# A change to a kernel

A Trainium2 kernel in raw Bass. Each change is traced through the code before it is run; then its result is given, and at the end why.

## The inputs

From the reference program:

~~~python
kernel_name = 'mk_hybrid_d1_jaxref_r8_27f811'
~~~

The reference program's inputs, by name, type and shape:

~~~text
L0_attn_a_x: float32 [8, 256, 128]
L0_attn_a_w_in_g: float32 [384, 128]
L0_attn_a_b_in_g: float32 [384]
L0_attn_a_w_out_g: float32 [128, 128]
L0_attn_a_b_out_g: float32 [128]
L0_attn_a_w_in_l: float32 [384, 128]
L0_attn_a_b_in_l: float32 [384]
L0_attn_a_w_out_l: float32 [128, 128]
L0_attn_a_b_out_l: float32 [128]
L0_attn_a_w_f: float32 [128, 256]
L0_attn_a_b_f: float32 [128]
L0_attn_b_w_qkv: float32 [128, 512]
L0_attn_b_b_qkv: float32 [512]
L0_attn_b_w_g: float32 [128, 256]
L0_attn_b_b_g: float32 [256]
L0_attn_b_w_p: float32 [256, 128]
L0_attn_b_b_p: float32 [128]
L0_ffn_cn_w1: float32 [128, 128]
L0_ffn_cn_b1: float32 [128]
L0_ffn_cn_w2: float32 [128, 64]
L0_ffn_cn_b2: float32 [64]
L0_ffn_cn_w3: float32 [64, 32]
L0_ffn_cn_b3: float32 [32]
L0_ffn_cn_w4: float32 [32, 1]
L0_ffn_cn_b4: float32 [1]
L0_ffn_gc_w1: float32 [128, 64]
L0_ffn_gc_b1: float32 [64]
L0_ffn_gc_w2: float32 [64, 32]
L0_ffn_gc_b2: float32 [32]
L0_ffn_gc_w3: float32 [32, 1]
L0_ffn_gc_b3: float32 [1]
L0_ffn_adaptive_range: float32 [1]
~~~

## The kernel

This version passes the check below. Parts that the changes do not touch are left out, as marked.

~~~python
from contextlib import ExitStack
import concourse.bass as bass
from concourse import mybir
F32 = mybir.dt.float32
F32R = mybir.dt.float32r
ALU = mybir.AluOpType
ACT = mybir.ActivationFunctionType
AX_X = mybir.AxisListType.X
P = 128
BATCH, SEQ, E = 8, 256, 128
TOK = BATCH * SEQ
TILES = TOK // P
UT = 512
UNITS = TOK // UT
TPU = UT // P
EPS = 1e-5
AH, AD = 16, 8
AG, AJ = 4, 4
# ... lines 19 to 21 left out
RH, RK, RV = 8, 16, 32
def columns(spec):
    at, out = 0, {}
    for name, width in spec:
# ... lines 26 to 28 left out
W_ATT, W_ATT_N = columns([
# ... lines 30 to 40 left out
class Chain:
    def __init__(self, eng, sem):
        self.eng, self.sem, self.n = eng, sem, 0
    def after(self, ins):
        self.n += 1
        ins.then_inc(self.sem, 1)
        self.eng.wait_ge(self.sem, self.n)
def layernorm_buffers(nc, ctx):
    sb = lambda name, shape: ctx.enter_context(nc.sbuf_tensor(f"ln_{name}", shape, F32))
    return {"xn": sb("xn", [P, TILES, E]), "xt": sb("xt", [P, TOK]), "stats": sb("stats", [P, TILES, 6]),
            "mv": sb("mv", [P, TILES, 2]), "std": sb("std", [P, TILES]), "rstd": sb("rstd", [P, TILES]),
            "shift": sb("shift", [P, TILES]),
            "eps": sb("eps", [P, 1])}
class LayerNorm:
    def __init__(self, nc, ctx, mem, tag):
        def sem(name):
            return ctx.enter_context(nc.semaphore(f"{tag}_{name}"))
        self.nc, self.x_res, self.bank = nc, mem["x_res"], None
        self.ident = mem["const"][:, CONST["ident"][0]:CONST["ident"][0] + P]
        ln = mem["ln"]
        self.xn, self.xt, self.stats, self.mv = ln["xn"], ln["xt"], ln["stats"], ln["mv"]
        self.std, self.rstd, self.shift, self.eps = ln["std"], ln["rstd"], ln["shift"], ln["eps"]
# ... lines 63 to 67 left out
        self.xt_ready = sem("xt_ready")
# ... lines 69 to 84 left out
    def normalise(self, act, u):
        act.wait_ge(self.rstd_ready, u + 1)
        for i in range(TPU * u, TPU * (u + 1)):
            self.nc.scalar.activation(self.xn[:, i, :], self.x_res[:, i, :], ACT.Identity,
                                      scale=self.rstd[:, i:i + 1], bias=self.shift[:, i:i + 1]
# ... lines 90 to 108 left out
    def copy(self, act, u):
        act.wait_ge(self.turned, u + 1)
        self.nc.scalar.copy(self.xt[:, UT * u:UT * (u + 1)], self.bank(u)[:, :]).then_inc(self.xt_ready, 1)
KINDS = "lg"
A_UNITS = 2 * UNITS
BATCHES = TOK // SEQ
HALVES = 2 * BATCHES
HT = UT // 2
EARLY = ("proj",)
def unit_of(v):
    return 2 * (v // 4) + v % 2
# ... lines 120 to 187 stand in the diff
        def ps(name, shape):
            return ctx.enter_context(nc.psum_tensor(name, shape, F32))
# ... lines 190 to 199 stand in the diff
        ml = sb("a_ml", [P, 2 * AJ, 2, AG], F32R)
        mrow = sb("a_mrow", [32, HT], F32R)
        o_raw = sb("a_o_raw", [P, 2, UT])
        o_val = sb("a_o_val", [P, UT])
        den = sb("a_den", [P, AH * UT // P])
        rec = sb("a_rec", [P, AH * UT // P])
        o_rec = sb("a_o_rec", [P, UT])
# ... lines 207 to 215 stand in the diff
        x_loaded = [sem(f"x_loaded{p}") for p in range(UNITS)]
        ident_loaded, w_loaded, w_out_loaded, aux_set = (
# ... lines 218 to 228 stand in the diff
        qk_loaded = [sem(f"qk_loaded{i}") for i in range(4)]
        v_ready = sem("v_ready")
# ... lines 231 to 237 stand in the diff
        o_stored, r_stored = sem("o_stored"), sem("r_stored")
        val_loaded, den_loaded, rec_loaded = sem("val_loaded"), sem("den_loaded"), sem("rec_loaded")
        rec_ready = sem("rec_ready")
        o_scaled = sem("o_scaled")
        x_done = sem("x_done")
        dve_chain, pool_chain = sem("a_dve_chain"), sem("a_pool_chain")
        block = ctx.enter_context(nc.Block())
        col = lambda name: slice(W_ATT[name][0], sum(W_ATT[name]))
# ... lines 246 to 251 stand in the diff
                _, u, part = key
# ... lines 253 to 267 stand in the diff
            load_x = lambda p: sp.dma_start(x_res[:, TPU * p:TPU * (p + 1), :], x_tiles[:, TPU * p:TPU * (p + 1), :]
                                            ).then_inc(x_loaded[p], 16)
            load_x(0)
            sp.dma_start(const[:, 0:P], dram["const"][:, 0:P]).then_inc(ident_loaded, 16)
            first = W_ATT["out_g"][0]
            sp.dma_start(wa[:, 0:first], dram["w_att"][:, 0:first]).then_inc(w_loaded, 16)
            for p in range(1, UNITS):
                load_x(p)
            for kind in range(2):
                for which in range(2):
                    dst = dram["parts"][kind][which].rearrange("(h r) t -> h r t", r=32)[:, 24:32, :]
                    src = dram["aux"][kind, which]
                    sp.dma_start(dst, bass.AP(src.tensor, src.offset, [[0, AH], [UT, 8], [1, UT]])
                                 ).then_inc(aux_set, 16)
            for e in events:
                if e[0] == "proj" and e[2] != "v":
                    _, u, k = e
# ... lines 285 to 291 stand in the diff
                    for part, r in zip((("hi", "lo", "hi"), ("hi", "hi", "lo"))[n], range(3)):
                        src = (hi if part == "hi" else lo)[k]
                        sp.dma_start(scratch[:, 8 * r:8 * r + 8, :], src[:, :].bitcast(F32)
                                     ).then_inc(parts_stored, 16)
                elif e[0] == "load":
                    v = e[1]
                    u, b = unit_of(v), v // 2 % 2
                    cols = slice(HT * b, HT * (b + 1))
# ... lines 300 to 316 stand in the diff
                        sp.dma_start(mem["w_rest"][:, :], dram["w_rest"]).then_inc(mem["rest_loaded"], 16)
                elif e[0] == "shift":
                    v = e[1]
# ... lines 320 to 326 stand in the diff
                    sp.wait_ge(o_evacuated, 2 * b + 2)
                    if b >= 1:
                        sp.wait_ge(val_loaded, 32 * b)
                        sp.wait_ge(den_loaded, 32 * b)
                    sp.dma_start(dram["o"].rearrange("a p t -> p a t"), o_raw[:, :, :]).then_inc(o_stored, 16)
                elif e[0] == "o_load":
# ... lines 333 to 336 left out
                    o, part = dram["o"].tensor, UT // 8
                    for dst, at, rows in ((den[0:96, :], 24 * UT, [[32 * UT, AJ], [UT, 3], [1, UT]]),
                                          (den[96:P, :], (P + 27) * UT, [[32 * UT, AJ], [part, 8], [1, part]])):
                        sp.dma_start(dst, bass.AP(o, at, rows)).then_inc(den_loaded, 16)
                    for dst, at, n in ((o_val[0:96, :], 0, 24), (o_val[96:P, :], P * UT, 8)):
                        sp.dma_start(dst, bass.AP(o, at, [[32 * UT, AJ], [UT, n], [1, UT]])).then_inc(val_loaded, 16)
                elif e[0] == "r_store":
# ... lines 344 to 347 left out
                    sp.dma_start(dram["r"], rec[:, :]).then_inc(r_stored, 16)
                elif e[0] == "r_load":
                    b = e[1]
                    sp.wait_ge(r_stored, 16 * (b + 1))
                    sp.dma_start(o_rec[:, :], bass.AP(dram["r"].tensor, 0, [[UT, AH], [0, 8], [1, UT]])
                                 ).then_inc(rec_loaded, 16)
# ... lines 354 to 361 stand in the diff
                for g in range(AG):
                    last = nc.gpsimd.memset(vx[i][:, :, 4 * g:4 * g + 4, 24 + g], 1.0)
                last.then_inc(zeroed, 1)
            for e in events:
                if e[0] == "biases":
                    pool.wait_ge(bias_ready, 1)
                    pool.wait_ge(ln.xn_ready, TILES)
                    for i in range(TILES):
                        ins = nc.gpsimd.tensor_tensor(x_res[:, i, :], x_res[:, i, :], bias[:, :], ALU.add)
                    ins.then_inc(bias_added, 1)
                elif e[0] == "scale":
                    b = e[1]
# ... lines 374 to 386 stand in the diff
                if p == 1:
                    ln.normalise_on_vector(dve, chain, 0)
            for e in events:
                if e[0] == "normalise":
                    ln.normalise_on_vector(dve, chain, e[1])
                elif e[0] == "next_stats":
                    dve.wait_ge(x_done, 2 * e[1] + 2)
# ... lines 394 to 396 left out
                elif e[0] == "proj" and e[2] != "v":
# ... lines 398 to 402 left out
                    at = W_ATT["b_in_" + kind_of(u)][0] + (1 if k == "k" else 0)
                    nc.vector.scalar_tensor_tensor(
# ... lines 405 to 423 stand in the diff
                    nc.vector.scalar_tensor_tensor(out=ml[:, :, 1, :], in0=mx[:, :, :], scalar=-1.0,
                                                   in1=ml[:, :, 0, :].bitcast(F32), op0=ALU.mult,
                                                   op1=ALU.subtract).then_inc(ml_ready, 1)
                    dve.wait_ge(ml_ready, v + 1)
                elif e[0] == "r_store":
                    b = e[1]
                    dve.wait_ge(den_loaded, 32 * (b + 1))
                    if b >= 1:
                        dve.wait_ge(r_stored, 16 * b)
# ... lines 433 to 439 stand in the diff
        @block.scalar
        def _(act):
            act.wait_ge(eps_set, 1)
            for u in range(UNITS):
                ln.deviation(act, u)
            for e in events:
# ... lines 446 to 451 left out
                elif e[0] == "proj" and e[2] != "v":
# ... lines 453 to 459 left out
                    at = W_ATT["b_in_" + kind_of(u)][0] + (1 if k == "k" else 0)
                    nc.scalar.activation(hi[k][:, :], bank[:, :], ACT.Identity, bias=wa[:, at:at + 1]
                                         ).then_inc(hi_ready, 1)
# ... lines 463 to 471 stand in the diff
                            vx[u % 4][:, :, 4 * g:4 * g + 4, off:off + 8],
                            bank[:, :].rearrange("p (t g j d) -> p t g j d", t=TPU, g=AG, j=AJ)[:, :, g, :, :])
                    ins.then_inc(v_ready, 1)
                elif e[0] == "weights":
                    for n, k in enumerate("gl"):
                        bank = in_bank(act, ("w", k))
                        nc.scalar.copy(w_out[k][:, :], bank[:, 0:E]).then_inc(w_ready, 1)
                elif e[0] == "shift":
                    v = e[1]
                    bank = in_bank(act, e)
                    if v >= 1:
# ... lines 483 to 503 stand in the diff
            def fill(key):
                n = use[key]
# ... lines 506 to 555 stand in the diff
                if e[0] == "xt":
                    fill(e)
                    ln.turn(pe, e[1])
                elif e[0] == "next_xt":
                    fill(e)
                    ln_next.turn(pe, e[1])
                elif e[0] == "proj":
                    _, u, part = e
                    at = W_ATT["in_" + kind_of(u)][0] + E * "qkv".index(part)
                    pe.wait_ge(w_loaded, 16)
                    pe.wait_ge(ln.xt_ready, u // 2 + 1)
                    first = UT * (u // 2)
# ... lines 568 to 572 left out
                    else:
                        ins = pe.matmul(bank[:, :], wa[:, at:at + E], xt[:, first:first + UT], start=True, stop=True)
                    ins.then_inc(work_mm, 1)
                elif e[0] == "weights":
                    pe.wait_ge(w_out_loaded, 16)
                    for k in "gl":
# ... lines 579 to 607 stand in the diff
                    pe.wait_ge(ml_ready, v + 1)
                    for t in range(2):
                        src = ml[:, AJ * t:AJ * (t + 1), :, :].rearrange("p j r g -> p (j r g)").bitcast(F32)
                        ins = pe.transpose(bank[0:32, P * t:P * (t + 1)], src, ln.ident)
                    ins.then_inc(work_mm, 1)
                elif e[0] == "st":
                    scores(e[1], e[2], e[3])
                elif e[0] == "pv":
# ... lines 616 to 629 stand in the diff
    def slot(i, n, k, m):
        c, d = 2 * k, 2 * k + 1
        first, second = 0 <= n < CYCLES, 0 <= m < CYCLES
        ev = []
        ev += [("g3", k, m), ("z", c, m)] if second else []
# ... lines 635 to 640 left out
    ev = [("ab", 0), ("g1", 0, 0), ("glob", 0), ("ab", 1), ("g1", 1, 0), ("glob", 1), ("ab", 2), ("glob", 2),
# ... lines 642 to 651 left out
def coupled_stage(nc, mem, tag, out, ln, ln_next):
    events = coupled_events()
# ... lines 654 to 657 left out
    with ExitStack() as ctx:
        def sb(name, shape):
            return ctx.enter_context(nc.sbuf_tensor(f"{tag}_{name}", shape, F32))
        def ps(name, shape):
            return ctx.enter_context(nc.psum_tensor(f"{tag}_{name}", shape, F32))
        def sem(name):
            return ctx.enter_context(nc.semaphore(f"{tag}_{name}"))
# ... lines 665 to 706 left out
        x_done = sem("x_done")
# ... lines 708 to 710 left out
        if out is not None:
            @block.sync
            def _(sp):
                for u in range(UNITS):
                    sp.wait_ge(x_done, u + 1)
# ... lines 716 to 739 left out
        def _(dve):
# ... lines 741 to 749 left out
            for e in events:
# ... lines 751 to 754 left out
                elif e == ("c", 0, 0):
                    dve.wait_ge(glob_act, 3)
                    TS(k0[:, :], tg[:, :], k7[:, 0:1], 0.1, ALU.mult, ALU.add).then_inc(k0_ready, 1)
                    dve.wait_ge(k0_ready, 1)
                if e[0] == "c":
                    _, t, n = e
                    dve.wait_ge(t_ready, done[("tanh", t, n)])
                    for b in range(2):
                        cols = slice(SEQ * b, SEQ * (b + 1))
# ... lines 764 to 766 left out
                    if n < CYCLES - 1:
# ... lines 768 to 775 left out
                        TT(h_sb[t][:, :], t_sb[t][:, :], base[t][:, :], ALU.add).then_inc(h_ready, 1)
                elif e[0] == "poly":
# ... lines 778 to 789 left out
                    TT(s[:, 5, :], s[:, 1, :], s[:, 0, :], ALU.add).then_inc(ab_ready, 1)
# ... lines 791 to 800 left out
                elif e[0] == "add":
# ... lines 802 to 805 left out
                    TT(x_res[:, tiles, :], x_res[:, tiles, :], axn[:, tiles, :], ALU.add).then_inc(x_done, 1)
                elif e[0] == "stats" and ln_next is not None:
                    dve.wait_ge(x_done, e[1] + 1)
# ... lines 809 to 812 left out
        def _(act):
# ... lines 814 to 816 left out
            for e in events:
                if e[0] == "g1":
                    _, t, n = e
                    if n == 0:
# ... lines 821 to 823 left out
                        nc.scalar.copy(b_sb[t][:, :], pb[t][:, :]).then_inc(b_ready, 1)
# ... lines 825 to 831 left out
                elif e[0] == "g3":
                    _, i, n = e
                    act.wait_ge(l3_mm, done[("l3", i, n)])
                    half = slice(64 * i, 64 * i + 64)
                    gelu(g3[half, :], p3[half, :], wcol("b3")[half]).then_inc(g3_ready, 1)
                elif e[0] == "glob":
# ... lines 838 to 842 left out
                    else:
                        nc.scalar.activation(tg[:, :], pg[:, 2 * BATCH:3 * BATCH], ACT.Tanh, bias=hg3[:, 0:1],
                                             scale=0.5).then_inc(glob_act, 1)
# ... lines 846 to 852 left out
                elif e[0] == "alpha":
                    u = e[1]
                    act.wait_ge(ab_ready, u // 2 + 1)
                    for k in range(TPU):
                        n, t = TPU * u + k, TPU * (u % 2) + k
                        ins = nc.scalar.activation(axn[:, n, :], ln.xn[:, n, :], ACT.Copy,
                                                   scale=ab[u // 2][:, 4, t:t + 1])
# ... lines 860 to 866 left out
        def _(pe):
# ... lines 868 to 872 left out
            for e in events:
# ... lines 874 to 877 left out
                if e[0] == "ab":
                    t = e[1]
                    cols = slice(UT * t, UT * (t + 1))
                    pe.matmul(pa[t][:, :], wcol("c1"), ln.xt[:, cols], start=True, stop=True).then_inc(a_mm, 1)
                    if pb[t] is pg:
                        pe.wait_ge(glob_act, 3)
                    pe.matmul(pb[t][:, :], c1s[:, :], ln.xt[:, cols], start=True, stop=True).then_inc(b_mm, 1)
# ... lines 885 to 914 left out
                elif e[0] == "z":
# ... lines 916 to 918 left out
                    half = slice(64 * (t // 2), 64 * (t // 2) + 64)
# ... lines 920 to 934 left out
PROJ = ("q", "qs", "k", "ks", "v0", "v1", "g0", "g1")
HG = 2
ITEMS = [(t, hg) for t in range(TPU) for hg in range(HG)]
def retention_events():
    ev = []
    for u in range(UNITS + 1):
        after = {}
        if u > 0:
            after = {1: [("var", u - 1)], 2: [("rec", u - 1)],
# ... lines 944 to 959 left out
def retention_stage(nc, mem, ln, ln_next):
    with ExitStack() as ctx:
        def sb(name, shape):
            return ctx.enter_context(nc.sbuf_tensor(f"r_{name}", shape, F32))
        def ps(name, shape):
            return ctx.enter_context(nc.psum_tensor(f"r_{name}", shape, F32))
        def sem(name):
            return ctx.enter_context(nc.semaphore(f"r_{name}"))
# ... lines 968 to 974 left out
        qbd = [sb(f"qbd{i}", [P, RH, UT]) for i in range(2)]
        w_v, b_v = sb("w_v", [P, 2 * E]), sb("b_v", [P, 2 * E])
        val = sb("val", [P, TILES, 2 * E])
# ... lines 978 to 988 left out
        events = retention_events()
        keys = [("w_v",), ("b_v",)] + [(k, u) for u in range(UNITS) for k in PROJ]
        keys += [e for e in events if e[0] in ("kt", "u", "var", "spread", "proj", "next_xt")]
        use = {k: n for n, k in enumerate(keys)}
        mine = [key for key in keys if key[0] != "next_xt"]
        filled = {key: n + 1 for n, key in enumerate(mine)}
        ln_next.bank = lambda u: work[use[("next_xt", u)] % 3]
        centred = sem("centred")
        zeroed = sem("zeroed")
        work_mm = sem("work_mm")
# ... lines 999 to 1015 left out
        x_done = sem("x_done")
        dve_chain = sem("dve_chain")
        block = ctx.enter_context(nc.Block())
        def in_bank(eng, key):
            eng.wait_ge(work_mm, filled[key])
            return work[use[key] % 3]
        def read(key):
            kind = key[0]
# ... lines 1024 to 1034 left out
        def _(sp):
            for u in range(UNITS):
                sp.wait_ge(rot_ready, 2 * u + 1)
                if u < 2:
                    sp.wait_ge(zeroed, u + 1)
# ... lines 1040 to 1045 left out
        def _(pool):
            nc.gpsimd.memset(qbd[0][:, :, :], 0.0).then_inc(zeroed, 1)
# ... lines 1048 to 1161 left out
        def _(pe):
            def fill(key):
                if use[key] >= 3:
                    pe.wait_ge(*read(keys[use[key] - 3]))
                return work[use[key] % 3]
# ... lines 1167 to 1172 left out
            for u in range(UNITS):
                cols = slice(UT * u, UT * (u + 1))
# ... lines 1175 to 1265 left out
def build(nc, ins, out):
    parts = nc.dram_tensor("scratch_parts", (2, 2, AH * 32, UT), F32, kind="Internal").ap()
    dram = dict(ins)
    dram["parts"] = [[parts[kind, which] for which in range(2)] for kind in range(2)]
    dram["o"] = nc.dram_tensor("scratch_o", (2, P, UT), F32, kind="Internal").ap()
    dram["r"] = nc.dram_tensor("scratch_r", (P, AH * UT // P), F32, kind="Internal").ap()
    with ExitStack() as ctx:
        mem = {
            "x_res": ctx.enter_context(nc.sbuf_tensor("x_res", [P, TILES, E], F32)),
            "w_att": ctx.enter_context(nc.sbuf_tensor("w_att", [P, W_ATT_N], F32)),
            "w_rest": ctx.enter_context(nc.sbuf_tensor("w_rest", [P, W_REST_N], F32)),
            "const": ctx.enter_context(nc.sbuf_tensor("const", [P, CONST_N], F32)),
# ... lines 1278 to 1280 left out
        ln = [LayerNorm(nc, ctx, mem, f"ln{i}") for i in range(4)]
# ... lines 1282 to 1285 left out
def _constants():
# ... lines 1287 to 1296 left out
    half = E // 2
    scale_vec = (np.arange(0, E, 2, dtype=f32) + f32(0.4 * E)) / f32(1.4 * E)
    scale = scale_vec[None, :].astype(np.float64) ** (pos[:, None].astype(np.float64) / 512.0)
# ... lines 1300 to 1312 left out
        at, n = CONST[name]
# ... lines 1314 to 1332 left out
        at, n = spec[name]
# ... lines 1334 to 1336 left out
def kernel(**inputs):
# ... lines 1338 to 1344 left out
    spread = lambda v: np.broadcast_to(v[None, :], (P, v.shape[0]))
    order = np.arange(E).reshape(AG, AJ, AD)
    rows = np.concatenate([order[:3].transpose(1, 0, 2).reshape(-1), order[3].reshape(-1)])
# ... lines 1348 to 1362 left out
    for half in range(2):
# ... lines 1364 to 1378 left out
    ins = {n: nc.dram_tensor("in_" + n, v.shape, F32, kind="ExternalInput").ap() for n, v in arrays.items()}
# ... lines 1380 to 1383 left out
~~~

## The check

Each version is built for the chip and then run in the instruction-level simulator with its race detector on. The run must end, and the outputs must be finite and agree with the reference within bounds. A version can fail by a data race, a semaphore race, a deadlock, NaN or inf, wrong values, a read of memory that it has not written, or a refusal by the build. The simulator fills memory that was never written with NaN and refuses most reads of bytes that still belong to an earlier tile.

## Change 1, to the kernel above

~~~diff
--- before.py
+++ after.py
@@ -120,68 +120,71 @@
 def kind_of(v):
     return KINDS[v % 2]
 def attention_events():
-    chunks = [8 if kind_of(v) == "g" else 4 for v in range(HALVES)]
-    banks = [16 if kind_of(v) == "g" else 8 for v in range(HALVES)]
-    maxima = lambda v: [("max", v, n) for n in range(banks[v])]
+    quads = [4 if kind_of(v) == "g" else 2 for v in range(HALVES)]
     more = {}
     add = lambda v, c, *ev: more.setdefault((v, c), []).extend(ev)
     for p in range(1, UNITS):
         add(p - 1, 0, ("normalise", p), ("xt", p))
-        for n, part in enumerate("kqv"):
-            add(4 * (p - 1), 1 + n, ("proj", 2 * p, part))
-            add(4 * (p - 1) + 1, 3 + n, ("proj", 2 * p + 1, part))
-    add(1, 4, ("weights",))
-    add(3, 2, ("biases",))
+        add(4 * (p - 1), 1, ("proj", 2 * p, "k"), ("proj", 2 * p, "q"))
+        add(4 * (p - 1) + 1, 0, ("proj", 2 * p, "v"), ("load", 4 * p), ("proj", 2 * p + 1, "k"))
+        add(4 * (p - 1) + 1, 1, ("proj", 2 * p + 1, "q"), ("proj", 2 * p + 1, "v"), ("load", 4 * p + 1))
+        add(4 * (p - 1) + 3, 0, ("load", 4 * p + 2))
+        add(4 * p, 0, ("load", 4 * p + 3))
+    add(1, 2, ("weights",))
+    add(3, 1, ("biases",))
     for v in range(HALVES):
-        add(v + 1, 1, ("evac", v))
+        add(v, quads[v] - 1, ("evac", v))
     for b in range(BATCHES):
-        add(2 * b + 2, 1, ("o_store", b))
-        add(2 * b + 2, 3, ("o_load", b))
-        add(2 * b + 3, 2, ("r_store", b))
-        add(2 * b + 3, 4, ("r_load", b))
-        add(2 * b + 3, 6, ("scale", b))
-        add(2 * b + 4, 2, ("fuse", b))
+        add(2 * b + 2, 0, ("o_store", b))
+        add(2 * b + 2, 1, ("o_load", b))
+        add(2 * b + 3, 1, ("r_store", b))
+        add(2 * b + 3, 2, ("r_load", b))
+        add(2 * b + 3, 3, ("scale", b))
+        add(2 * b + 4, 1, ("fuse", b))
+    maxima = lambda v: [("max", v, c, pair) for c in range(quads[v]) for pair in range(2)]
     ev = [("xt", 0)] + [("proj", 0, part) for part in "kqv"] + [("load", 0)]
-    ev += [("proj", 1, part) for part in "kqv"] + [("load", 1), ("load", 2)]
+    ev += [("proj", 1, part) for part in "kqv"] + [("load", 1), ("load", 2), ("load", 3)]
     ev += maxima(0) + [("minus", 0), ("shift", 0)] + maxima(1) + [("minus", 1), ("shift", 1)]
-    for v in range(HALVES):
-        spread = maxima(v + 2) if v + 2 < HALVES else []
-        if v + 3 < HALVES:
-            ev.append(("load", v + 3))
-        ev += [("st", v, 0, 0), ("st", v, 0, 1)]
-        for c in range(chunks[v]):
-            ev += [("exp", v, c, 0), ("exp", v, c, 1)]
-            ahead = spread[c * len(spread) // chunks[v]:(c + 1) * len(spread) // chunks[v]]
-            if c + 1 < chunks[v]:
-                ahead = ahead[:1] + [("st", v, c + 1, 0)] + ahead[1:] + [("st", v, c + 1, 1)]
-            ev += ahead
-            extra = more.pop((v, c), [])
-            ev += [e for e in extra if e[0] in EARLY]
-            ev.append(("pv", v, c))
-            ev += [e for e in extra if e[0] not in EARLY]
-        if spread:
+    steps = [(v, c) for v in range(HALVES) for c in range(quads[v])]
+    ev += [("st", 0, 0, 0), ("st", 0, 0, 1)]
+    for n, (v, c) in enumerate(steps):
+        ahead = [("max", v + 2, c, pair) for pair in range(2)] if v + 2 < HALVES else [None, None]
+        after = [("st", *steps[n + 1], pair) for pair in range(2)] if n + 1 < len(steps) else [None, None]
+        ev += [("exp", v, c, j) for j in range(4)]
+        if n > 0:
+            ev += more.pop(steps[n - 1], [])
+        ev += [e for pair in zip(after, ahead) for e in pair if e]
+        ev.append(("pv", v, c))
+        if c == quads[v] - 1 and v + 2 < HALVES:
             ev.append(("minus", v + 2))
-            more.setdefault((v + 1, 0), []).insert(0, ("shift", v + 2))
+            more.setdefault((v, c), []).insert(0, ("shift", v + 2))
     tail = [ev_ for key in sorted(more) for ev_ in more[key]]
     last = UNITS - 1
     early = [("next_stats", p) for p in range(last)] + [("next_norm", p) for p in range(last)]
     early += [("next_xt", p) for p in range(last)]
     at = tail.index(("evac", HALVES - 1)) + 1
     ev += tail[:at] + early + tail[at:] + [("next_stats", last), ("next_norm", last), ("next_xt", last)]
-    return ev, chunks, banks
+    return ev, quads
 def attention_stage(nc, mem, dram, x_in, ln, ln_next):
-    events, chunks, banks = attention_events()
-    first_chunk = [sum(chunks[:v]) for v in range(HALVES + 1)]
-    first_bank = [sum(banks[:v]) for v in range(HALVES + 1)]
-    keys = []
+    events, quads = attention_events()
+    first_quad = [sum(quads[:v]) for v in range(HALVES + 1)]
+    pair_keys, keys = [], []
     for e in events:
         if e[0] == "weights":
-            keys += [("w", "g"), ("w", "l"), ("bias",)]
-        elif e[0] in ("xt", "proj", "max", "shift", "fuse", "next_xt"):
+            keys += [("w", "g"), ("w", "l")]
+            pair_keys.append(("bias",))
+        elif e[0] in ("max", "fuse"):
+            pair_keys.append(e)
+        elif e[0] == "st":
+            keys += [("st", *e[1:3], 2 * e[3] + i) for i in range(2)]
+        elif e[0] in ("xt", "proj", "shift", "next_xt"):
             keys.append(e)
     use = {key: n for n, key in enumerate(keys)}
-    mine = [key for key in keys if key[0] not in ("xt", "next_xt")]
-    filled = {key: n + 1 for n, key in enumerate(mine)}
+    pair_use = {key: n for n, key in enumerate(pair_keys)}
+    filled = {key: n + 1 for n, key in enumerate(key for key in keys if key[0] not in ("xt", "next_xt"))}
+    pair_filled = {key: n + 1 for n, key in enumerate(pair_keys)}
+    exp_count = {("st", *e[1:]): n + 1 for n, e in enumerate(e for e in events if e[0] == "exp")}
+    max_count = {e: n + 1 for n, e in enumerate(e for e in events if e[0] == "max")}
     with ExitStack() as ctx:
         def sb(name, shape, dt=F32):
             return ctx.enter_context(nc.sbuf_tensor(name, shape, dt))
@@ -190,10 +193,10 @@
         def sem(name):
             return ctx.enter_context(nc.semaphore(name))
         x_res, wa, const = mem["x_res"], mem["w_att"], mem["const"]
-        qbd = [sb(f"a_qbd{i}", [P, AG, AJ, UT], F32R) for i in range(2)]
+        qst = [sb(f"a_qst{i}", [P, AG, UT], F32R) for i in range(2)]
         kst = [sb(f"a_kst{i}", [P, AG, UT], F32R) for i in range(2)]
         vx = [sb(f"a_vx{i}", [P, TPU, AH, 32]) for i in range(4)]
-        probs = [sb(f"a_probs{i}", [P, 1024]) for i in range(4)]
+        probs = [sb(f"a_probs{i}", [P, 2048]) for i in range(3)]
         hi = {k: sb(f"a_{k}hi", [P, UT], F32R) for k in "kq"}
         lo = {k: sb(f"a_{k}lo", [P, UT], F32R) for k in "kq"}
         mx = sb("a_mx", [P, 2 * AJ, AG])
@@ -207,9 +210,9 @@
         o_nrm = [sb(f"a_o_nrm{i}", [P, UT]) for i in range(2)]
         w_out = {k: sb(f"a_w_out_{k}", [P, E]) for k in KINDS}
         bias = sb("a_bias", [P, E])
-        st = [ps(f"a_st{i}", [P, 512]) for i in range(3)]
+        pairs = [ps(f"a_pair{i}", [P, 1024]) for i in range(2)]
         work = [ps(f"a_work{i}", [P, 512]) for i in range(3)]
-        pv_bank = [ps(f"a_pv{i}", [P, 512]) for i in range(2)]
+        pv_bank = ps("a_pv", [P, 512])
         ln.bank = lambda u: work[use[("xt", u)] % 3]
         ln_next.bank = lambda u: work[use[("next_xt", u)] % 3]
         xt = ln.xt
@@ -218,11 +221,11 @@
             sem(n) for n in ("ident_loaded", "w_loaded", "w_out_loaded", "aux_set"))
         eps_set = sem("eps_set")
         zeroed = sem("zeroed")
-        zeroed_too = sem("zeroed_too")
         w_ready = sem("w_ready")
         bias_ready = sem("bias_ready")
         bias_added = sem("bias_added")
         work_mm = sem("work_mm")
+        pair_mm = sem("pair_mm")
         max_done = sem("max_done")
         hi_ready, lo_ready = sem("hi_ready"), sem("lo_ready")
         parts_stored = sem("parts_stored")
@@ -231,7 +234,6 @@
         ml_ready = sem("ml_ready")
         mrow_ready = sem("mrow_ready")
         mrow_placed = sem("mrow_placed")
-        st_ready = sem("st_ready")
         probs_ready = sem("probs_ready")
         pv_done = sem("pv_done")
         o_evacuated = sem("o_evacuated")
@@ -246,6 +248,9 @@
         def in_bank(eng, key):
             eng.wait_ge(work_mm, filled[key])
             return work[use[key] % 3]
+        def in_pair(eng, key):
+            eng.wait_ge(pair_mm, pair_filled[key])
+            return pairs[pair_use[key] % 2]
         def read(key):
             kind = key[0]
             if kind == "proj":
@@ -253,15 +258,13 @@
                 return {"k": (lo_ready, 2 * u + 1), "q": (lo_ready, 2 * u + 2), "v": (v_ready, u + 1)}[part]
             if kind == "w":
                 return w_ready, 1 + "gl".index(key[1])
-            if kind == "bias":
-                return bias_ready, 1
-            if kind == "max":
-                return max_done, first_bank[key[1]] + key[2] + 1
-            return {"xt": ln.xt_ready, "next_xt": ln_next.xt_ready, "shift": mrow_ready, "fuse": x_done}[kind], key[1] + 1
-        def max_step(v, n):
-            if kind_of(v) == "g":
-                return n // 8, n % 8 // 2, 2 * (n % 2), 2
-            return n // AG, n % AG, 0, 4
+            if kind == "st":
+                return probs_ready, exp_count[key]
+            return {"xt": ln.xt_ready, "next_xt": ln_next.xt_ready, "shift": mrow_ready}[kind], key[1] + 1
+        def emptied(key):
+            if key[0] == "max":
+                return max_done, max_count[key]
+            return (bias_ready, 1) if key[0] == "bias" else (x_done, key[1] + 1)
         @block.sync
         def _(sp):
             x_tiles = x_in.rearrange("(i p) e -> p i e", p=P)
@@ -285,7 +288,7 @@
                     n = "kq".index(k)
                     if u >= 2 and n == 0:
                         for b in range(2):
-                            sp.wait_ge(qk_loaded[2 * b + u % 2], 80 * (u // 2))
+                            sp.wait_ge(qk_loaded[2 * b + u % 2], 32 * (u // 2))
                     sp.wait_ge(hi_ready, 2 * u + n + 1)
                     sp.wait_ge(lo_ready, 2 * u + n + 1)
                     scratch = dram["parts"][u % 2][n].rearrange("(h r) t -> h r t", r=32)
@@ -300,17 +303,12 @@
                     sp.wait_ge(parts_stored, 96 * (u + 1))
                     if v < 4:
                         sp.wait_ge(aux_set, 64)
-                        sp.wait_ge(zeroed, 2 if u else 1)
-                        sp.wait_ge(zeroed_too, 1)
                     else:
-                        sp.wait_ge(st_ready, 2 * first_chunk[v - 3])
-                    sp.dma_start(kst[u % 2][:, :, cols].bitcast(F32),
-                                 dram["parts"][u % 2][0].rearrange("(g p) t -> p g t", p=P)[:, :, cols]
-                                 ).then_inc(qk_loaded[v % 4], 16)
-                    queries = dram["parts"][u % 2][1].rearrange("(g j r) t -> j r g t", g=AG, j=AJ)
-                    for j in range(AJ):
-                        sp.dma_start(qbd[u % 2][32 * j:32 * j + 32, :, j, cols].bitcast(F32),
-                                     queries[j][:, :, cols]).then_inc(qk_loaded[v % 4], 16)
+                        sp.wait_ge(work_mm, filled[("st", v - 4, quads[v - 4] - 1, 3)])
+                    for which, stack in enumerate((kst, qst)):
+                        sp.dma_start(stack[u % 2][:, :, cols].bitcast(F32),
+                                     dram["parts"][u % 2][which].rearrange("(g p) t -> p g t", p=P)[:, :, cols]
+                                     ).then_inc(qk_loaded[v % 4], 16)
                     if v == 2:
                         sp.dma_start(wa[:, first:], dram["w_att"][:, first:]).then_inc(w_out_loaded, 16)
                         sp.dma_start(const[:, P:], dram["const"][:, P:]).then_inc(mem["rest_loaded"], 16)
@@ -320,7 +318,7 @@
                     cols = slice(HT * (v // 2 % 2), HT * (v // 2 % 2 + 1))
                     sp.wait_ge(mrow_ready, v + 1)
                     for j in range(AJ):
-                        sp.dma_start(qbd[v % 2][32 * j + 24:32 * j + 26, :, j, cols].bitcast(F32),
+                        sp.dma_start(qst[v % 2][32 * j + 24:32 * j + 26, :, cols].bitcast(F32),
                                      mrow[8 * j:8 * j + 8, :].bitcast(F32)).then_inc(mrow_placed, 16)
                 elif e[0] == "o_store":
                     b = e[1]
@@ -354,8 +352,6 @@
         @block.gpsimd
         def _(pool):
             nc.gpsimd.memset(ln.eps[:, :], EPS).then_inc(eps_set, 1)
-            nc.gpsimd.memset(qbd[0][:, 2:4, :, :].bitcast(F32), 0.0).then_inc(zeroed, 1)
-            nc.gpsimd.memset(qbd[1][:, :, :, :].bitcast(F32), 0.0).then_inc(zeroed, 1)
             for i in range(4):
                 nc.gpsimd.memset(vx[i][:, :, :, :], 0.0).then_inc(pool_chain, 1)
                 pool.wait_ge(pool_chain, 1 + i)
@@ -374,13 +370,12 @@
                     pool.wait_ge(val_loaded, 32 * (b + 1))
                     pool.wait_ge(rec_loaded, 16 * (b + 1))
                     if b >= 2:
-                        pool.wait_ge(work_mm, filled[("fuse", b - 2)])
+                        pool.wait_ge(pair_mm, pair_filled[("fuse", b - 2)])
                     nc.gpsimd.tensor_tensor(o_nrm[b % 2][:, :], o_val[:, :], o_rec[:, :], ALU.mult
                                             ).then_inc(o_scaled, 1)
         @block.vector
         def _(dve):
             chain = Chain(dve, dve_chain)
-            nc.vector.memset(qbd[0][:, 0:2, :, :].bitcast(F32), 0.0).then_inc(zeroed_too, 1)
             for p in range(UNITS):
                 dve.wait_ge(x_loaded[p], 16)
                 ln.statistics(chain, p)
@@ -405,19 +400,23 @@
                         out=lo[k][:, :], in0=bank[:, :], scalar=wa[:, at:at + 1],
                         in1=hi[k][:, :].bitcast(F32), op0=ALU.add, op1=ALU.subtract).then_inc(lo_ready, 1)
                 elif e[0] == "weights":
-                    bank = in_bank(dve, ("bias",))
+                    bank = in_pair(dve, ("bias",))
                     dve.wait_ge(w_out_loaded, 16)
                     nc.vector.tensor_tensor(bias[:, :], bank[:, 0:E], wa[:, col("b_f")], ALU.add).then_inc(bias_ready, 1)
                 elif e[0] == "max":
-                    _, v, n = e
-                    bank = in_bank(dve, e)
-                    qt, g, j, heads = max_step(v, n)
-                    nc.vector.tensor_reduce(mx[:, AJ * qt + j:AJ * qt + j + heads, g],
-                                            bank[:, :].rearrange("p (h k) -> p h k", h=heads), AX_X, ALU.max
-                                            ).then_inc(max_done, 1)
+                    _, v, c, pair = e
+                    bank = in_pair(dve, e)
+                    most = mx[:, :, :].rearrange("p (t j) g -> p j g t", j=AJ)[:, 2 * pair:2 * pair + 2]
+                    if kind_of(v) == "g":
+                        nc.vector.tensor_reduce(most[:, :, c, :], bank[:, :].rearrange("p (j t k) -> p j t k", j=2, t=2),
+                                                AX_X, ALU.max).then_inc(max_done, 1)
+                    else:
+                        nc.vector.tensor_reduce(most[:, :, 2 * c:2 * c + 2, :],
+                                                bank[:, :].rearrange("p (j g t k) -> p j g t k", j=2, g=2, t=2),
+                                                AX_X, ALU.max).then_inc(max_done, 1)
                 elif e[0] == "minus":
                     v = e[1]
-                    dve.wait_ge(max_done, first_bank[v + 1])
+                    dve.wait_ge(max_done, max_count[("max", v, quads[v] - 1, 1)])
                     if v >= 1:
                         dve.wait_ge(mrow_ready, v)
                     chain.after(nc.vector.tensor_scalar(ml[:, :, 0, :], mx[:, :, :], -1.0, None, ALU.mult))
@@ -433,7 +432,7 @@
                     nc.vector.reciprocal(rec[:, :], den[:, :]).then_inc(rec_ready, 1)
                 elif e[0] == "fuse":
                     b = e[1]
-                    bank = in_bank(dve, e)
+                    bank = in_pair(dve, e)
                     dve.wait_ge(bias_added, 1)
                     xs = x_res[:, 2 * b:2 * b + 2, :].rearrange("p i e -> p (i e)")
                     nc.vector.tensor_tensor(xs, bank[:, 0:SEQ], xs, ALU.add).then_inc(x_done, 1)
@@ -463,9 +462,9 @@
                 elif e[0] == "proj":
                     u = e[1]
                     bank = in_bank(act, e)
-                    act.wait_ge(zeroed, 3 + u % 4)
+                    act.wait_ge(zeroed, 1 + u % 4)
                     if u >= 4:
-                        act.wait_ge(pv_done, first_chunk[4 * (u // 2 - 2) + 2 + u % 2 + 1])
+                        act.wait_ge(pv_done, first_quad[4 * (u // 2 - 2) + 2 + u % 2 + 1])
                     for g in range(AG):
                         off = 8 * (g % 3)
                         ins = nc.scalar.copy(
@@ -483,21 +482,20 @@
                         act.wait_ge(mrow_placed, 64 * v)
                     nc.scalar.copy(mrow[:, :], bank[0:32, 0:HT]).then_inc(mrow_ready, 1)
                 elif e[0] == "exp":
-                    _, v, c, half = e
-                    n = first_chunk[v] + c
-                    m = 2 * n + half
-                    act.wait_ge(st_ready, m + 1)
-                    if n >= 4:
-                        act.wait_ge(pv_done, n - 3)
-                    nc.scalar.activation(probs[n % 4][:, 512 * half:512 * (half + 1)], st[m % 3][:, :],
+                    _, v, c, j = e
+                    n = first_quad[v] + c
+                    bank = in_bank(act, ("st", v, c, j))
+                    if n >= 3:
+                        act.wait_ge(pv_done, n - 2)
+                    nc.scalar.activation(probs[n % 3][:, 512 * j:512 * (j + 1)], bank[:, :],
                                          ACT.Exp, scale=A_SCALE).then_inc(probs_ready, 1)
                 elif e[0] == "evac":
                     v = e[1]
                     at = HT * (v % 2)
-                    act.wait_ge(pv_done, first_chunk[v + 1])
+                    act.wait_ge(pv_done, first_quad[v + 1])
                     if v >= 2:
                         act.wait_ge(o_stored, 16 * (v // 2))
-                    nc.scalar.copy(o_raw[:, :, at:at + HT], pv_bank[v % 2][:, :].rearrange("p (a t) -> p a t", a=2)
+                    nc.scalar.copy(o_raw[:, :, at:at + HT], pv_bank[:, :].rearrange("p (a t) -> p a t", a=2)
                                    ).then_inc(o_evacuated, 1)
         @block.tensor
         def _(pe):
@@ -506,50 +504,70 @@
                 if n >= 3:
                     pe.wait_ge(*read(keys[n - 3]))
                 return work[n % 3]
-            def scores(v, c, half):
+            def fill_pair(key):
+                n = pair_use[key]
+                if n >= 2:
+                    pe.wait_ge(*emptied(pair_keys[n - 2]))
+                return pairs[n % 2]
+            def scores(v, c, pair):
                 u, b = unit_of(v), v // 2 % 2
-                m = 2 * (first_chunk[v] + c) + half
-                if c == 0 and half == 0:
+                if c == 0 and pair == 0:
                     pe.wait_ge(mrow_placed, 64 * (v + 1))
-                if m >= 3:
-                    pe.wait_ge(probs_ready, m - 2)
-                q, k, out = qbd[u % 2], kst[u % 2], st[m % 3]
-                if kind_of(v) == "g":
-                    g, kt = c // 2, c % 2
-                    at = HT * b + P * kt
-                    pairs = q[:, g, 2 * half:2 * half + 2, HT * b:HT * (b + 1)]
-                    ins = pe.matmul(out[:, :].rearrange("p (j q) -> p j q", j=2), k[:, g, at:at + P], pairs,
-                                    start=True, stop=True)
-                else:
-                    g, at = 2 * (c % 2) + half, HT * b + P * (c // 2)
-                    ins = pe.matmul(out[:, :].rearrange("p (j q) -> p j q", j=4), k[:, g, at:at + P],
-                                    q[:, g, :, at:at + P], start=True, stop=True)
-                ins.then_inc(st_ready, 1)
+                banks = [fill(("st", v, c, 2 * pair + i)) for i in range(2)]
+                q, k = qst[u % 2], kst[u % 2]
+                steps = [(c, HT * b + P * kt, HT * b, HT) for kt in range(2)]
+                if kind_of(v) == "l":
+                    steps = [(2 * c + g, HT * b + P * t, HT * b + P * t, P) for g in range(2) for t in range(2)]
+                for n, (g, at, first, width) in enumerate(steps):
+                    for i in range(2):
+                        rows = slice(32 * (2 * pair + i), 32 * (2 * pair + i) + 32)
+                        ins = pe.matmul(banks[i][:, width * n:width * (n + 1)], k[rows, g, at:at + P],
+                                        q[rows, g, first:first + width], start=True, stop=True)
+                        if n == len(steps) - 1:
+                            ins.then_inc(work_mm, 1)
+            def maxima(v, c, pair):
+                u, b = unit_of(v), v // 2 % 2
+                bank = fill_pair(("max", v, c, pair))
+                if c == 0 and pair == 0:
+                    pe.wait_ge(qk_loaded[v % 4], 32 * (v // 4 + 1))
+                q, k = qst[u % 2], kst[u % 2]
+                steps = [(c, HT * b + P * qt, HT * b, HT) for qt in range(2)]
+                if kind_of(v) == "l":
+                    steps = [(2 * c + g, HT * b + P * t, HT * b + P * t, P) for g in range(2) for t in range(2)]
+                for n, (g, at, first, width) in enumerate(steps):
+                    for i in range(2):
+                        rows = slice(32 * (2 * pair + i), 32 * (2 * pair + i) + 32)
+                        ins = pe.matmul(bank[:, 512 * i + width * n:512 * i + width * (n + 1)], q[rows, g, at:at + P],
+                                        k[rows, g, first:first + width], start=True, stop=True)
+                ins.then_inc(pair_mm, 1)
             def outputs(v, c):
                 u, b = unit_of(v), v // 2 % 2
-                n = first_chunk[v] + c
-                pe.wait_ge(probs_ready, 2 * n + 2)
+                n = first_quad[v] + c
+                pe.wait_ge(probs_ready, 4 * n + 4)
                 if c == 0:
                     pe.wait_ge(v_ready, u + 1)
-                    if v >= 2:
-                        pe.wait_ge(o_evacuated, v - 1)
-                pr, val = probs[n % 4], vx[u % 4]
+                    if v >= 1:
+                        pe.wait_ge(o_evacuated, v)
+                pr, val = probs[n % 3], vx[u % 4]
                 if kind_of(u) == "g":
-                    g, kt = c // 2, c % 2
-                    for j in range(AJ):
-                        ins = pe.matmul(pv_bank[1][32 * j:32 * j + 32, HT * (g // 3):HT * (g // 3 + 1)],
-                                        val[:, 2 * b + kt, 4 * g + j, :], pr[:, HT * j:HT * (j + 1)],
-                                        start=(kt == 0 and g in (0, 3)), stop=(kt == 1 and g in (2, 3)))
+                    for kt in range(2):
+                        for j in range(AJ):
+                            at = 512 * j + HT * kt
+                            ins = pe.matmul(pv_bank[32 * j:32 * j + 32, HT * (c // 3):HT * (c // 3 + 1)],
+                                            val[:, 2 * b + kt, 4 * c + j, :], pr[:, at:at + HT],
+                                            start=(kt == 0 and c == 0), stop=(kt == 1 and c in (2, 3)),
+                                            skip_group_check=True)
                 else:
-                    t = 2 * b + c // 2
-                    for half in range(2):
-                        g = 2 * (c % 2) + half
-                        out = HT * (g // 3) + P * (c // 2)
-                        for j in range(AJ):
-                            at = 512 * half + P * j
-                            ins = pe.matmul(pv_bank[0][32 * j:32 * j + 32, out:out + P],
-                                            val[:, t, 4 * g + j, :], pr[:, at:at + P],
-                                            start=(g in (0, 3)), stop=(g in (2, 3)))
+                    for i in range(2):
+                        g = 2 * c + i
+                        for t in range(2):
+                            out = HT * (g // 3) + P * t
+                            for j in range(AJ):
+                                at = 512 * j + P * (2 * i + t)
+                                ins = pe.matmul(pv_bank[32 * j:32 * j + 32, out:out + P],
+                                                val[:, 2 * b + t, 4 * g + j, :], pr[:, at:at + P],
+                                                start=(g == 0 and t == 0), stop=(g in (2, 3)),
+                                                skip_group_check=True)
                 ins.then_inc(pv_done, 1)
             pe.wait_ge(ident_loaded, 16)
             for e in events:
@@ -579,29 +597,16 @@
                         bank = fill(("w", k))
                         pe.matmul(bank[:, 0:E], wa[:, col("out_" + k)], wa[:, col("f_" + k)], start=True, stop=True
                                   ).then_inc(work_mm, 1)
-                    bank = fill(("bias",))
+                    bank = fill_pair(("bias",))
                     pe.wait_ge(w_ready, 2)
                     for n, k in enumerate("gl"):
                         pe.matmul(bank[:, 0:E], wa[:, col("b_out_" + k)], wa[:, col("f_" + k)],
                                   start=(n == 0), stop=False)
                         ins = pe.matmul(bank[:, 0:E], wa[:, col("b_v_" + k)], w_out[k][:, :],
                                         start=False, stop=(n == 1))
-                    ins.then_inc(work_mm, 1)
+                    ins.then_inc(pair_mm, 1)
                 elif e[0] == "max":
-                    _, v, n = e
-                    u, b = unit_of(v), v // 2 % 2
-                    bank = fill(e)
-                    if n == 0:
-                        pe.wait_ge(qk_loaded[v % 4], 80 * (v // 4 + 1))
-                    q, k = qbd[u % 2], kst[u % 2]
-                    qt, g, j, heads = max_step(v, n)
-                    at = HT * b + P * qt
-                    own = slice(HT * b, HT * (b + 1)) if kind_of(u) == "g" else slice(at, at + P)
-                    width = 512 // heads
-                    for i in range(heads):
-                        ins = pe.matmul(bank[:, width * i:width * (i + 1)], q[:, g, j + i, at:at + P], k[:, g, own],
-                                        start=True, stop=True)
-                    ins.then_inc(work_mm, 1)
+                    maxima(*e[1:])
                 elif e[0] == "shift":
                     v = e[1]
                     bank = fill(e)
@@ -616,14 +621,14 @@
                     outputs(e[1], e[2])
                 elif e[0] == "fuse":
                     b = e[1]
-                    bank = fill(e)
+                    bank = fill_pair(e)
                     pe.wait_ge(o_scaled, b + 1)
                     for t in range(2):
                         for i, k in enumerate(KINDS):
                             at = HT * i + P * t
                             ins = pe.matmul(bank[:, P * t:P * (t + 1)], o_nrm[b % 2][:, at:at + P],
                                             w_out[k][:, :], start=(i == 0), stop=(i == 1))
-                    ins.then_inc(work_mm, 1)
+                    ins.then_inc(pair_mm, 1)
 CYCLES, PAIRS = 3, UNITS // 2
 FILL = 128
 def coupled_events():
~~~

### Trace

1. The diff, hunk by hunk.
- Events: chunks become `quads` (2 for kind "l", 4 for "g"); extras of a step are popped one step later; loads and projections move.
- Keys: `keys` over the three `work` banks, `pair_keys` over two new pairs; `exp_count`, `max_count`.
- SBUF: `qbd` becomes `qst` [P,4,512]; `probs` becomes 3 x 2048.
- PSUM: `pairs` 2 x 1024, `work` 3 x 512, one `pv_bank`.
- Semaphores: `zeroed_too` and `st_ready` go, `pair_mm` comes.
- SP: `qk_loaded` totals 80 -> 32, a reuse wait on `work_mm`, `shift` target `qst`.
- Pool and DVE: `qbd` memsets go; `max` reduces a pair.
- ACT: `zeroed` 3+ -> 1+, exp in four parts, evac from one bank.
- PE: 32-row scores and maxima, new `start` flags in `outputs`.

2. Space. PSUM is 2x2 + 3 + 1 = 8 banks, the bank count. In SBUF `qbd` took 2 x 32 KiB and `qst` takes 2 x 8; `probs` goes from 16 to 24 KiB. The total falls.

3. Events at non-existent steps? `more` keys on even v use c 0 or 1, on odd v up to 3; these exist because v even is "l". `("weights",)` sits at (1,2), a "g" half. Keys at (16,..) and (15,3) stay in `tail`, where `("evac", 15)` is found. `max` for v+2 uses c from `quads[v]`, the same kind, so none is missing.

4. Loads against projections. For u >= 2 SP waits `qk_loaded[2 * b + u % 2]` for 32*(u//2). For u=2 that is loads 0 and 2, both in the prologue. For u=4 at (4,1), loads 4 and 6 were emitted at (1,0) and (3,0). For u=5 at (5,0), load 7 came from (4,0). Each load gives two DMAs, 32 in all, and PE waits 32*(v//4+1): exact. Load 4 (popped in step (1,1)) precedes max 4 (step (2,0)); load 7 (popped in (4,1)) precedes max 7 (v=5). Load 5 waits for `("st", 1, 1, 3)`, emitted in step (1,0), and is popped in step (2,0).

5. Is `qst` overwritten early? The load of v waits `filled[("st", v - 4, quads[v - 4] - 1, 3)]`. Maxima(v-4) are earlier on PE, whose matmuls complete in order. The shift DMA for v-4 is behind PE's `mrow_placed` wait at 64*(v-3). The shift for v comes after `minus`, which waits for the last max of v. The same wait protects `kst`.

6. Are all 32 contraction rows written without the memsets? Rows 0 to 23 of each head come from the hi/lo stores, rows 24 to 31 from the `aux` DMAs, and loads wait `aux_set` 64 and `parts_stored`. "(g p) t" with P=128 puts head 4g+j at partitions 32j. The old zero blocks served only the 128-row contraction, and now rows 32j:32j+32 are used on both operands. The shift target at 32j+24 with `v % 2` equals `unit_of(v) % 2`. No unwritten byte is read.

7. Four score parts, three banks: deadlock? With no extras between, j0', j1', j2', j3' wait for exps j1, j2, j3, j0'. The last is later in event order than its `st`. ACT reaches exp(n+1,0) needing `pv_done` >= n-1, meaning pv steps 0 to n-2, already issued ahead of `st(n+1)`. ACT's earlier extras of step n precede `st(n+1)` too, and evac among them waits for pv(n-1). With one extra x the waits are x on j1, j0' on j2, j1' on j3, j2' on x, j3' on j0'. No cycle. For step 0, j3 waits for exp(0,0,0), which waits only for j0's increment.

8. `work_mm` count. The last loop trip increments for i=0, then i=1, matching the order of the two `st` keys. `xt` and `next_xt` are excluded from `filled`, as their banks are signalled by `turned`. `pair_mm` gets one each from max, bias and fuse, and all readers and the Pool `scale` wait use `pair_filled`.

9. Row tiles. The Trainium skill's PSUM page says two TensorE writes from different row tiles of one tiling mode into one bank x quadrant collide. In `scores` row tile 2*pair+i writes `banks[i]`, a separate bank. In `maxima` it writes columns 512*i on, the i-th 2 KiB bank of the pair. Before another tile enters a bank, `fill` or `fill_pair` waits for its reader, hence for the former matmuls. Start 96 with 32 rows is one of 0/32/64/96, which the skill's TensorE page allows. Each output is at most 256 columns wide and stays in one bank.

10. Max layout. "g": columns 512i+256qt match "(j t k)" with k=256. "l": n=2g+t, width 128, matches "(j g t k)". The output view maps to `mx[4t + j, g]`, which `ml` consumes. The input has four free dimensions, j/g/t/k at steps 512/256/128/1, and the output three; the four-dimensional operand form holds both. A DVE read over two banks is allowed on trn2. `minus` waits for the last `max_count`, and DVE's wait on `ml_ready` precedes the next max, so `mx` is not overwritten early.

11. PV accumulation. "g": `start` only at kt=0, c=0, per quadrant j. It clears the whole bank for that quadrant. Columns 0:256 accumulate c=0..2; c=3 finds bits clear in 256:512, overwrites, then adds for kt=1. "l": g=0,t=0 starts; t=1 overwrites columns 128:256; g=1,2 add; g=3 overwrites 256:512. A `start` at g=1,t=0 would have lost sums; there is none. `skip_group_check=True` covers the several regions, though the builder's handling of it is not printed.

12. Probabilities. "g" writes 512j+256kt and reads the same; "l" writes 512j+128(2i+t) and reads the same. `probs_ready` 4n+4 covers four exps. `probs[n % 3]` is rewritten after `pv_done` n-2, meaning pv step n-3 is done. Value tiles 2b+kt and heads 4c+j match the stationary keys.

13. One `pv_bank`. outputs(v,0) waits `o_evacuated` v. evac(v-1) stands in step (v,0) before pv(v,0), and waits for `first_quad[v]`. evac(2) waits `o_stored` 16: o_store(0) is popped in (2,1), evac(2) in (3,0). No read meets a write in the bank.

14. Remaining. `zeroed` now gets only the four `vx` increments, so 1+u%4 fits. For u=4 the `vx` reuse wait is `first_quad[3]`, the end of v=2, unit 0's last half. `next_stats` up to p=2 needs `x_done` 6, and fuse(5) is popped at (15,0). Waits in the left-out `proj` and `o_load` lines cannot be traced; the k, q order per unit and the unit order stay.

15. Weighing. No fault was found. The riskiest new access is the row-tiled PSUM writing in `scores`, closed by `banks[i]` and the `fill` waits; after it comes the shared `pv_bank` start clearing, closed by the single `start` per quadrant. The residual risk is a builder rule on start partition 96 or on the reduce shape. The forecast is a pass.

Verdict before the run: it passes the check (chance of passing: 82 in 100).

### Result

The version passed the check. It also gave the right result on a Trainium2 chip.

## Why change 1 passed

A near version deadlocked:

~~~text
DeadlockException: Deadlock detected!
simulate(): machine quiescent with 50 timeline(s) still parked — deadlock:
  core 0 I-1082: parked on SemWait { wait: SyncWait { sync_type: semaphore, id: 105, ant_name: Some("ln0_turned"), wait_mode: sem_ge_imm, wait_value: Some(2), wait_reg: None }, receive_overhead_ns: 8 }
  core 0 I-114: parked on SemWait { wait: SyncWait { sync_type: semaphore, id: 141, ant_name: Some("hi_ready"), wait_mode: sem_ge_imm, wait_value: Some(5), wait_reg: None }, receive_overhead_ns: 0 }
[cut]
~~~

From that version to this one (the hunks that bear on the fault; one other is left out):

~~~diff
--- before.py
+++ after.py
@@ -142,20 +144,19 @@
     maxima = lambda v: [("max", v, c, pair) for c in range(quads[v]) for pair in range(2)]
     ev = [("xt", 0)] + [("proj", 0, part) for part in "kqv"] + [("load", 0)]
-    ev += [("proj", 1, part) for part in "kqv"] + [("load", 1), ("load", 2)]
+    ev += [("proj", 1, part) for part in "kqv"] + [("load", 1), ("load", 2), ("load", 3)]
     ev += maxima(0) + [("minus", 0), ("shift", 0)] + maxima(1) + [("minus", 1), ("shift", 1)]
     steps = [(v, c) for v in range(HALVES) for c in range(quads[v])]
     ev += [("st", 0, 0, 0), ("st", 0, 0, 1)]
     for n, (v, c) in enumerate(steps):
-        if c == 0 and v + 3 < HALVES:
-            ev.append(("load", v + 3))
         ahead = [("max", v + 2, c, pair) for pair in range(2)] if v + 2 < HALVES else [None, None]
         after = [("st", *steps[n + 1], pair) for pair in range(2)] if n + 1 < len(steps) else [None, None]
         ev += [("exp", v, c, j) for j in range(4)]
+        if n > 0:
+            ev += more.pop(steps[n - 1], [])
         ev += [e for pair in zip(after, ahead) for e in pair if e]
         ev.append(("pv", v, c))
         if c == quads[v] - 1 and v + 2 < HALVES:
             ev.append(("minus", v + 2))
-            more.setdefault((v + 1, 0), []).insert(0, ("shift", v + 2))
-        ev += more.pop((v, c), [])
+            more.setdefault((v, c), []).insert(0, ("shift", v + 2))
     tail = [ev_ for key in sorted(more) for ev_ in more[key]]
     last = UNITS - 1
~~~

The most breakable place is the schedule of four score parts per step over three `work` banks. The fourth part of a step refills the bank of its own first part, so in `fill` PE waits for that part's exp. Any ACT event placed before that exp but issued by PE after the fourth part closes a cycle.

The near version did this. It ran `more.pop((v, c), [])` after `pv`, so `("xt", 1)` followed the scores of step (0,1) and preceded `exp` (0,1,0). ACT is then parked in `copy`, where `self.turned` must reach `u + 1`: the message's `ln0_turned` at 2. PE, whose park is likely in the cut part, waits in `("st", 0, 1, 3)` for `("exp", 0, 1, 0)` and never reaches the turn. SP's `hi_ready` at 5 is `("proj", 2, "k")`, a follower.

The passing version pops `steps[n - 1]` after the four exps of step n and before the next scores. Between those scores and their exps only `max`, `pv` and `minus` remain, none of them ACT's. The rule, from the code: each queue is in order, so the reader of a bank must not stand behind work that PE issues after the refill.

The trace in hindsight. The forecast was right. Step 7 decided it: its bank-by-bank waits, with "ACT's earlier extras of step n precede `st(n+1)` too", are what the near version lacks.

Step 4 is false where it says load 5 waits for `("st", 1, 1, 3)`, "emitted in step (1,0)", and "is popped in step (2,0)". `quads[1]` is 4, so the key is `("st", 1, 3, 3)`, emitted in step (1,2), and load 5 is popped in that same step, just before those scores. SP waits ahead of PE there, yet PE needs nothing later from SP to reach them.

Step 7 worked only zero or one extra per step. The pass settles the doubts on start partition 96, the reduce shape and `skip_group_check`. Step 14 left `proj` and `o_load` open on left-out lines.

To carry over. When one step fills more parts than there are rotating banks, list PE's and ACT's event orders side by side and check that no ACT event stands before the freeing exp while PE issues its partner after the refill.
